# A change to a kernel

A Trainium2 kernel in raw Bass. Each change is traced through the code before it is run; then its result is given, and at the end why.

## The inputs

From the reference program:

~~~python
kernel_name = 'mk_gnn_preln_d1_gnn_r32_4f10e0'
_drawn_inputs = setup_inputs
def setup_inputs(seed: int=0):
    np.random.seed(seed)
    _w = jnp.asarray
    def _rec_inputs():
        import jax
        import jax.numpy as jnp
        _gk = jax.random.key(seed)
        x = -0.0003713 + 1 * jax.random.normal(jax.random.fold_in(_gk, 1), (50000, 256), jnp.float32)
        src = jax.random.randint(jax.random.fold_in(_gk, 2), (50000,), 0, 50000, jnp.int32)
        dst = jnp.minimum((50000 * jax.random.uniform(jax.random.fold_in(_gk, 3), (50000,)) ** 2.0).astype(jnp.int32), 49999)
        _o = jnp.argsort(dst, stable=True)
        src = src[_o]
        dst = dst[_o]
        edge_type_7 = jax.random.randint(jax.random.fold_in(_gk, 12), (50000,), 0, 7, jnp.int32)
        return (x, src, dst, edge_type_7)
    x, src, dst, edge_type_7 = _rec_inputs()
    def _L0_gnn_setup():
        import jax, jax.numpy as jnp
        import numpy as np
        N = 50000
        E = 350000
        IN_C = 256
        OUT_C = 256
        N_EDGE_TYPE = 7
        key = jax.random.key(seed)
        k1, k2, k3, k4 = jax.random.split(key, 4)
        x = jax.random.normal(k1, (N, IN_C), dtype=jnp.float32)
        edge_index = jax.random.randint(k2, (2, E), 0, N, dtype=jnp.int64)
        edge_type = jax.random.randint(k3, (E,), 0, N_EDGE_TYPE, dtype=jnp.int64)
        avg_degree = 7
        std = np.sqrt(2.0 / float(avg_degree * IN_C + avg_degree * OUT_C))
        a = np.sqrt(3.0) * std
        weights = jax.random.uniform(k4, (N_EDGE_TYPE * IN_C, OUT_C), dtype=jnp.float32, minval=-a, maxval=a)
        return {'x': x, 'edge_index': edge_index, 'edge_type': edge_type, 'weights': weights}
    _L0_gnn_all = _L0_gnn_setup()
    _L0_gnn_in = {k: v for k, v in _L0_gnn_all.items() if k in ('weights',)}
    del _L0_gnn_all
    return {'x': x, 'src': src, 'dst': dst, 'edge_type_7': edge_type_7, 'L0_gnn_weights': _L0_gnn_in['weights']}
def setup_inputs(seed=0):
    import zlib
    import numpy as np
    out = dict(_drawn_inputs(seed))
    spreads = {}
    factors = {}
    for name, (base, spread) in spreads.items():
        noise = np.random.default_rng([zlib.crc32(name.encode()), seed]).standard_normal(out[name].shape)
        drawn = base * np.exp(spread * noise) if base else spread * noise
        out[name] = jnp.asarray(drawn.astype(out[name].dtype))
    for name, factor in factors.items():
        out[name] = (out[name] * factor).astype(out[name].dtype)
    return out
~~~

## The kernel

This version passes the check below. Parts that the changes do not touch are left out, as marked.

~~~python
from contextlib import ExitStack
import concourse.bass as bass
from concourse import mybir
ALU = mybir.AluOpType
ACT = mybir.ActivationFunctionType
AX = mybir.AxisListType
F32 = mybir.dt.float32
F16 = mybir.dt.float16
I32 = mybir.dt.int32
P = 128
EPS = 1e-5
U = 4
R = 2 * U
AHEAD = 3
RS = 4
GROUPS = 4
WIN_P, WIN_R = 92, 2
WIN = WIN_P * WIN_R
ROW = 260
SENT = 65535
MASKED = 1024
def gnn_kernel(nc, x, src, dst, etype, weights, out):
    N, D = x.shape
    E = src.shape[0]
    T = weights.shape[0] // D
    KB = D // P
    EP = 125
    TILES = E // EP
    TG = TILES // GROUPS
    CH = (TG * EP + T * (P - 1)) // P
    NCH = GROUPS * CH
    SUP = 4 * P
    NS = -(-N // SUP)
    NB = 4 * NS
    LASTP = (N - (NS - 1) * SUP) // 4
    RB = TG // U
    CB = CH // U
    assert E == EP * TILES and TILES % (4 * U) == 0 and TG % U == 0 and CH % U == 0 and 4 * CH <= 512 and NB <= 512
    assert CB == RB + 1 and CH % R == 0 and (CB - AHEAD - 1) % 2 == 0 and NS % RS == 2 and E < SENT and N < SENT and T <= 8 and LASTP * 4 == N - (NS - 1) * SUP
    y_dram = nc.dram_tensor("y_by_position", (E + WIN, ROW), F32, kind="Internal").ap()
    with ExitStack() as ctx:
        def sb(name, shape, dt):
            return ctx.enter_context(nc.sbuf_tensor(name, shape, dt))
        def pb(name, shape, dt=F32):
            return ctx.enter_context(nc.psum_tensor(name, shape, dt))
        def sem(name):
            return ctx.enter_context(nc.semaphore(name))
# ... lines 48 to 52 left out
        zeros16 = sb("zeros16", [P, 512], F16)
# ... lines 54 to 59 left out
        W = sb("W", [P, KB, T, D], F32)
        epsc = sb("epsc", [P, 1], F32)
        src_i = sb("src_i", [P, TILES], I32)
        dst_i = sb("dst_i", [P, TILES], I32)
        typ_i = sb("typ_i", [P, TILES], I32)
        t_i = [sb(f"t_i{n}", [P, TILES], I32) for n in range(4)]
        typ_f = sb("typ_f", [P, TILES], F32)
        bucket_f = sb("bucket_f", [P, TILES + 1], F32)
        slot_lo = sb("slot_lo", [P, TILES], F32)
        slot_hi = sb("slot_hi", [P, TILES], F32)
        lows = sb("lows", [P, TILES, 2], F16)
        highs = sb("highs", [P, TILES], F32)
        keys = sb("keys", [P, TILES], F32)
        YW = RS * 4 * WIN_R * ROW
        space = sb("space", [P, max(YW, 2 * T * TILES + NCH * T)], F32)
        is_type = space[:, 0:T * TILES].rearrange("p (t j) -> p t j", t=T)
        run_type = space[:, T * TILES:2 * T * TILES].rearrange("p (t j) -> p t j", t=T)
        ctyp_w = space[:, 2 * T * TILES:2 * T * TILES + NCH * T].rearrange("p (g c t) -> p g c t", g=GROUPS, c=CH)
        yw = space[:, 0:YW].rearrange("p (n w c) -> p n w c", n=RS, w=4)
        tot = sb("tot", [P, 3, T * GROUPS], F32)
        tot_i = sb("tot_i", [P, 2, T * GROUPS], I32)
        nch = sb("nch", [P, GROUPS, T], F32)
        cend = sb("cend", [P, GROUPS, T], F32)
# ... lines 83 to 95 left out
        GW = 512
# ... lines 97 to 105 left out
        sub_f = sb("sub_f", [P, TILES], F32)
        is_sub = sb("is_sub", [P, TILES, 4], F16)
        hist = sb("hist", [P, 4], F32)
        oh = sb("oh", [P, U, NB], F16)
        HT = 2 * U
        ohs = oh[:, :, :].rearrange("p u b -> p (u b)").rearrange("p (n t s) -> p n t s", n=2, t=HT)
        junk = sb("junk", [P, NB], F16)
        pos4 = sb("pos4", [P, U], F32)
        pos4_i = sb("pos4_i", [P, 3, U], I32)
        ohhi = sb("ohhi", [P, U, CH], F16)
        ohlo = sb("ohlo", [P, U, P], F16)
        vals = sb("vals", [P, U, 4, CH], F16)
        m_i = sb("m_i", [P, 4, CH], I32)
        m2_i = sb("m2_i", [P, 6, CH], I32)
        dst_t = sb("dst_t", [P, NCH], I32)
        pos_t = sb("pos_t", [P, NCH], I32)
        key_t = sb("key_t", [P, NCH], F32)
        gidx = sb("gidx", [P, R], I32)
        sidx = sb("sidx", [P, R], I32)
        xg = sb("xg", [P, R, D], F32)
        st = sb("st", [P, R, 6], F32)
        mv = sb("mv", [P, R, 2], F32)
        nm = sb("nm", [P, R], F32)
        sd = sb("sd", [P, R], F32)
        rstd = sb("rstd", [P, R], F32)
        h = sb("h", [P, 4, D], F32)
        hT = sb("hT", [P, 4, D], F32)
        yb = sb("yb", [P, R, ROW], F32)
        xs = sb("xs", [P, RS, 4 * D], F32)
        ob = sb("ob", [P, 2, 4 * D], F32)
        ge = sb("ge", [P, 2, 4, WIN_R], F32)
        keym = sb("keym", [P, 2, 4, WIN_R], F16)
        key_i = sb("key_i", [P, 2, 2, 4, WIN_R], I32)
        local = sb("local", [P, 2, 4, WIN_R], F32)
        krow = sb("krow", [P, 2, 4 * WIN], F16)
        cnt = sb("cnt", [P, 2, 4 * WIN_R], F32)
        wgt = sb("wgt", [P, 2, 4 * WIN_R], F32)
# ... lines 143 to 145 left out
        pM = pb("pM", [P, 512])
# ... lines 147 to 164 left out
        s_pre = sem("s_pre")
        s_rank = sem("s_rank")
        s_run = sem("s_run")
        s_small = sem("s_small")
        s_hi = sem("s_hi")
        s_lo = sem("s_lo")
        s_val = sem("s_val")
        s_vala = sem("s_vala")
        s_perm = sem("s_perm")
        s_mread = sem("s_mread")
        s_tab = sem("s_tab")
        s_tabs = sem("s_tabs")
        s_gidx = sem("s_gidx")
        s_sidx = sem("s_sidx")
# ... lines 179 to 208 left out
        CONSTS = 9
        INITS = 10
        ADDV = (3,)
        ADDP = [w for w in range(4) if w not in ADDV]
        NA = 4 - len(ADDV)
        KEYS = 4
        LOADS = 80
        TABS = 8
        FIRST, MIDDLE, LAST = 1, 2, 3
        def schedule(eng, turn):
            NONE = (0, False, None, None, None)
            LONE = (CB - AHEAD - 1) // 2
            def plain(m, perm=MIDDLE):
                return [(m, True, perm, None, None), (m + 1, True, MIDDLE, None, None)]
            def seam(g, more):
                q = g * CB + 2 * LONE
                m = g * RB + 2 * RB
                first = (m, False, LAST, g + 1, None)
                turn(q, [first, (m, True, None, None, g + 1) if more else NONE])
                turn(q + 2, plain(m + 1, FIRST) if more else [NONE, NONE], tabs=g + 1)
            turn(0, plain(RB + AHEAD), first=True)
            with eng.Fori(1, LONE) as i:
                turn(i * 2, plain(i * 2 + RB + AHEAD))
            with eng.Fori(0, GROUPS - 2) as g:
                seam(g, True)
                with eng.Fori(0, LONE) as i:
                    turn(g * CB + CB + i * 2, plain(g * RB + 2 * RB + AHEAD + i * 2))
            seam(GROUPS - 2, False)
            with eng.Fori(0, CB // 2 - 1) as i:
                turn(i * 2 + (GROUPS - 1) * CB, [NONE, NONE])
            turn(GROUPS * CB - 2, [NONE, NONE], last=True)
        @block.sync
        def _(sp):
            sp.dma_start(src_i[0:EP, :], src.rearrange("(p j) -> p j", j=TILES)).then_inc(s_load, 16)
            sp.dma_start(typ_i[0:EP, :], etype.rearrange("(p j) -> p j", j=TILES)).then_inc(s_load, 16)
            sp.dma_start(dst_i[0:EP, :], dst.rearrange("(p j) -> p j", j=TILES)).then_inc(s_load, 16)
            wv = weights.rearrange("(t b p) n -> b p t n", b=KB, p=P)
            for b in range(KB):
                sp.dma_start(W[:, b, :, :], wv[b]).then_inc(s_w, 16)
            sp.wait_ge(s_zrow, 1)
            sp.dma_start(y_dram[E:E + WIN, :].rearrange("(p r) c -> p (r c)", r=WIN_R),
                         zrow[0:WIN_P, :]).then_inc(s_zst, 16)
            sp.wait_ge(s_zst, 16)
            for k in range(R):
                sp.wait_ge(s_sc[k], 16 * NCH // R)
            def load(s, j, first, parts=P):
                _, starts = nc.values_load_multi_w_load_instructions(
                    bstart_i[0:1, bass.ds(s * 4, 4)], engines=[mybir.EngineType.SP], min_val=0, max_val=E)
                if not first:
                    sp.wait_ge(s_fin, (s - RS + 1) * NA)
                    sp.wait_ge(s_finv, (s - RS + 1) * len(ADDV))
                sp.dma_start(xs[0:parts, j, :],
                             x[bass.ds(s * SUP, 4 * parts), :].rearrange("(p w) c -> p (w c)", w=4)
                             ).then_inc(s_win[j], 16)
                for w in range(4):
                    sp.dma_start(yw[0:WIN_P, j, w, :],
                                 y_dram[bass.ds(starts[w], WIN), :].rearrange("(p r) c -> p (r c)", r=WIN_R)
                                 ).then_inc(s_win[j], 16)
            for j in range(RS):
                load(j, j, True)
            with sp.Fori(1, NS // RS) as t:
                for j in range(RS):
                    load(t * RS + j, j, False)
            load(NS - 2, 0, False)
            load(NS - 1, 1, False, LASTP)
        def add_edge(pool, bk, e):
            steps = [0]
            def step(ins):
                steps[0] += 1
                ins.then_inc(s_ostep, 1)
                pool.wait_ge(s_ostep, steps[0])
            pool.dma_start(orow[0:1, :], y_dram[bass.ds(e, 1), :]).then_inc(s_oin, 16)
            pool.dma_start(okey[:, 0:1], y_dram[bass.ds(e, 1), D:D + 1].to_broadcast([P, 1])).then_inc(s_oin, 16)
            pool.wait_ge(s_oin, 32)
            step(pool.tensor_copy(okey_i[:, :], okey[:, 0:1]))
# ... lines 284 to 293 left out
            node = nc.s_assert_within((bk // 4) * SUP + bk % 4 + (key % P) * 4, 0, N - 1)
            pool.dma_start(out[bass.ds(node, 1), :], orow[0:1, 0:D], accum_op=ALU.add).then_inc(s_oout, 16)
            pool.wait_ge(s_oout, 16)
            for s in (s_oin, s_ostep, s_oout):
# ... lines 298 to 300 left out
        def _(pool):
            small = dict(allow_small_or_imprecise_dtypes=True)
            pool.iota(iota_b[:, :], [[1, NB]], base=0, channel_multiplier=0, **small).then_inc(s_const, 1)
            pool.iota(iota_f[:, :], [[1, P]], base=0, channel_multiplier=0, **small).then_inc(s_const, 1)
            pool.iota(rowidx[:, :], [[1, WIN_R]], base=0, channel_multiplier=WIN_R, **small).then_inc(s_const, 1)
            pool.wait_ge(s_init, INITS)
            for t, ones, pattern, base, mult, op in (
# ... lines 308 to 312 left out
                pool.affine_select(out=t[:, :], in_=ones[:, 0:P], pattern=pattern, compare_op=op, fill=0.0,
                                   base=base, channel_multiplier=mult).then_inc(s_const, 1)
            pool.memset(epsc[:, :], EPS).then_inc(s_const, 1)
            last_node = pool.to_reg(N - 1)
# ... lines 317 to 321 left out
            def gather(k, n, used=False):
                pool.wait_ge(s_start, 1)
                pool.wait_ge(s_gidx, n)
                if used:
                    pool.wait_ge(s_h, done)
                pool.indirect_dma_start(xg[:, k, :], None, x, bass.IndirectOffsetOnAxis(ap=gidx[:, k:k + 1], axis=0),
                                        bounds_check=last_node, oob_is_err=False).then_inc(s_gat[k], 16)
            def scatter(k):
                pool.wait_ge(s_start, 1)
                pool.wait_ge(s_sidx, done)
                pool.wait_ge(s_keys, done)
                pool.wait_ge(s_yb, done)
                pool.indirect_dma_start(y_dram[:, :], bass.IndirectOffsetOnAxis(ap=sidx[:, k:k + 1], axis=0),
                                        yb[:, k, :], None, bounds_check=last_edge, oob_is_err=False
                                        ).then_inc(s_sc[k], 16)
# ... lines 337 to 347 left out
            for n in range(2):
                pool.wait_ge(s_out[n], 16 * NS // 2)
            for k in range(R):
                pool.wait_ge(s_sc[k], 16 * NCH // R)
# ... lines 352 to 365 left out
        def _(v):
# ... lines 367 to 374 left out
            def link(ins):
                steps[0] += 1
                ins.then_inc(s_set, 1)
                v.wait_ge(s_set, steps[0])
            v.wait_ge(s_load, 48)
            S, Dn, Ty = src_i[0:EP, :], dst_i[0:EP, :], typ_i[0:EP, :]
            A, B, C, F = (t[0:EP, :] for t in t_i)
# ... lines 382 to 391 left out
            def count(i, first=False):
                for n in range(2):
                    if not first:
                        v.wait_ge(s_hmm, i * 2 + n - 1)
                    v.tensor_tensor(ohs[0:EP, n, :, :], iota_b[0:EP, 0:NS].unsqueeze(1).to_broadcast([EP, HT, NS]),
                                    super_h[0:EP, bass.ds((i * 2 + n) * HT, HT)].unsqueeze(2)
                                    .to_broadcast([EP, HT, NS]), ALU.is_equal).then_inc(s_hoh, 1)
            count(0, True)
            with v.Fori(1, TILES // (2 * HT)) as i:
                count(i)
            v.wait_ge(s_hmm, TILES // HT)
            v.tensor_copy(hist[0:NS, :], pP[0:NS, 0:4]).then_inc(s_hrow, 1)
            link(v.tensor_scalar(A, S, 2, P - 1, ALU.arith_shift_right, ALU.bitwise_and))
            link(v.tensor_scalar(B, Ty, 7, None, ALU.logical_shift_left))
            link(v.tensor_tensor(C, A, B, ALU.bitwise_or))
            link(v.tensor_copy(keys[0:EP, :], C))
            link(v.tensor_scalar(typ_f[0:EP, :], bucket_f[0:EP, 0:TILES], 1024.0, None, ALU.mult))
            v.wait_ge(s_init, INITS)
            link(v.tensor_tensor(gkey[0:EP, 0:TILES], typ_f[0:EP, :], C, ALU.add))
            link(v.tensor_scalar(bkey[:, :], iota_b[:, :], 1024.0, None, ALU.mult))
            link(v.tensor_scalar(A, Dn, SENT, None, ALU.bitwise_xor))
            link(v.tensor_scalar(B, A, 2047, None, ALU.bitwise_and))
            link(v.tensor_copy(lows[0:EP, :, 0], B))
            link(v.tensor_scalar(F, A, 11, 5, ALU.arith_shift_right, ALU.logical_shift_left))
            link(v.tensor_copy(highs[0:EP, :], F))
            link(v.tensor_copy(typ_f[0:EP, :], Ty))
            for t in range(T):
                v.tensor_scalar(is_type[0:EP, t, :], typ_f[0:EP, :], float(t), None, ALU.is_equal).then_inc(s_set, 1)
            steps[0] += T
            v.wait_ge(s_set, steps[0])
            for t in range(T):
                for g in range(GROUPS):
                    c = slice(g * TG, (g + 1) * TG)
                    v.tensor_tensor_scan(run_type[0:EP, t, c], onesf[0:EP, 0:TG], is_type[0:EP, t, c], 0.0,
                                         ALU.mult, ALU.add).then_inc(s_set, 1)
            steps[0] += T * GROUPS
            v.wait_ge(s_set, steps[0])
# ... lines 429 to 432 left out
            NTG = T * GROUPS
# ... lines 434 to 442 left out
            for t in range(T):
                v.tensor_tensor(run_type[0:EP, t, :].rearrange("p (g j) -> p g j", g=GROUPS),
                                run_type[0:EP, t, :].rearrange("p (g j) -> p g j", g=GROUPS),
                                slotbase[0:EP, t, :].unsqueeze(2).to_broadcast([EP, GROUPS, TG]),
                                ALU.add).then_inc(s_set, 1)
            steps[0] += T
            v.wait_ge(s_set, steps[0])
# ... lines 450 to 456 left out
            for g in range(GROUPS):
                v.tensor_tensor(ctyp_w[:, g, :, :], iota_f[:, 0:CH].unsqueeze(2).to_broadcast([P, CH, T]),
                                cend[:, g, :].unsqueeze(1).to_broadcast([P, CH, T]), ALU.is_ge).then_inc(s_set, 1)
            steps[0] += GROUPS
            v.wait_ge(s_set, steps[0])
# ... lines 462 to 473 left out
            link(v.tensor_copy(big_i[:, :], big[:, :]))
            v.tensor_tensor(blen[:, :], bcnt[:, :], bfit[:, :], ALU.mult).then_inc(s_start, 1)
            v.wait_ge(s_start, 1)
            def rank_hot(n, k, first=False):
                if not first:
                    v.wait_ge(s_run, n - U + 1)
                v.tensor_scalar(oh[0:EP, k, :], iota_b[0:EP, :], bucket_f[0:EP, bass.ds(n, 1)], None,
                                ALU.is_equal).then_inc(s_oh, 1)
            def rank_read(n, k):
                v.wait_ge(s_pre, n + 1)
                v.tensor_tensor_reduce(junk[0:EP, :], oh[0:EP, k, :], pP[0:EP, 0:NB], 1.0, 0.0, ALU.mult, ALU.add,
                                       pos4[0:EP, k:k + 1]).then_inc(s_rank, 1)
            def rank_split(m):
                v.wait_ge(s_rank, m * U + U)
                v.tensor_scalar(pos4_i[0:EP, 0, :], pos4[0:EP, :], -1.0, float(SENT), ALU.mult, ALU.add
                                ).then_inc(s_small, 1)
                v.wait_ge(s_small, m * 5 + 1)
                v.tensor_scalar(pos4_i[0:EP, 1, :], pos4_i[0:EP, 0, :], 2047, None, ALU.bitwise_and
                                ).then_inc(s_small, 1)
                v.tensor_scalar(pos4_i[0:EP, 2, :], pos4_i[0:EP, 0, :], 11, None, ALU.arith_shift_right
                                ).then_inc(s_small, 1)
                v.wait_ge(s_small, m * 5 + 3)
                v.tensor_copy(lows[0:EP, bass.ds(m * U, U), 1], pos4_i[0:EP, 1, :]).then_inc(s_small, 1)
                v.tensor_tensor(highs[0:EP, bass.ds(m * U, U)], highs[0:EP, bass.ds(m * U, U)],
                                pos4_i[0:EP, 2, :], ALU.add).then_inc(s_small, 1)
            def perm_hot(n, k, first):
                if not first:
                    v.wait_ge(s_perm, n - U + 1)
                v.tensor_scalar(ohhi[0:EP, k, :], iota_b[0:EP, 0:CH], slot_hi[0:EP, bass.ds(n, 1)], None,
                                ALU.is_equal).then_inc(s_hi, 1)
                v.tensor_scalar(ohlo[0:EP, k, :], iota_b[0:EP, 0:P], slot_lo[0:EP, bass.ds(n, 1)], None,
                                ALU.is_equal).then_inc(s_lo, 1)
            def perm_vals(n, k, small):
                if k == 0:
                    v.wait_ge(s_small, small)
                v.wait_ge(s_hi, n + 1)
                v.tensor_tensor(vals[0:EP, k, 0:2, :], ohhi[0:EP, k, :].unsqueeze(1).to_broadcast([EP, 2, CH]),
                                lows[0:EP, bass.ds(n, 1), :].rearrange("p a b -> p (a b)")
                                .unsqueeze(2).to_broadcast([EP, 2, CH]), ALU.mult).then_inc(s_val, 1)
            def tables(g):
                v.wait_ge(s_perm, (g + 1) * TG)
                v.tensor_copy(m_i[:, :, :].rearrange("p a c -> p (a c)"), pM[:, 0:4 * CH]).then_inc(s_tab, 1)
                n = g * TABS
                c = bass.ds(g * CH, CH)
                v.wait_ge(s_tab, n + 1)
                v.tensor_copy(key_t[:, c], m_i[:, 3, :]).then_inc(s_tab, 1)
                v.tensor_scalar(m2_i[:, 0, :], m_i[:, 2, :], 5, 11, ALU.arith_shift_right, ALU.logical_shift_left
                                ).then_inc(s_tab, 1)
                v.tensor_scalar(m2_i[:, 1, :], m_i[:, 2, :], 31, 11, ALU.bitwise_and, ALU.logical_shift_left
                                ).then_inc(s_tab, 1)
                v.wait_ge(s_tab, n + 4)
                v.tensor_tensor(m2_i[:, 2, :], m2_i[:, 0, :], m_i[:, 0, :], ALU.bitwise_or).then_inc(s_tab, 1)
                v.tensor_tensor(m2_i[:, 3, :], m2_i[:, 1, :], m_i[:, 1, :], ALU.bitwise_or).then_inc(s_tab, 1)
                v.wait_ge(s_tab, n + 6)
                v.tensor_scalar(dst_t[:, c], m2_i[:, 2, :], SENT, None, ALU.bitwise_xor).then_inc(s_tab, 1)
                v.tensor_scalar(pos_t[:, c], m2_i[:, 3, :], SENT, None, ALU.bitwise_xor).then_inc(s_tab, 1)
            stats_end = v.alloc_register("stats_count")
            v.reg_mov(stats_end, 0)
            def stats(q, k, b):
                j = b % 2 * U + k
                v.wait_ge(s_gat[j], q * (16 // 2) + (16 if b % 2 == 0 else 8))
                v.bn_stats(st[:, j, :], xg[:, j, :]).then_inc(s_st, 1)
            def means(q, b):
                v.reg_add(stats_end, stats_end, U)
# ... lines 538 to 543 left out
                j = b % 2 * U
                v.tensor_scalar(nm[:, j:j + U], mv[:, j:j + U, 0], -1.0, None, ALU.mult).then_inc(s_nm, 1)
            def inverse(q, b):
                v.wait_ge(s_sd, q + 1)
                j = b % 2 * U
                v.reciprocal(rstd[:, j:j + U], sd[:, j:j + U]).then_inc(s_rstd, 1)
            def batch(q, b, m, rank, perm, tab=None, first_rank=False, first_perm=False, last=False):
                if b is not None:
                    inverse(q, b)
                for k in range(U):
                    if b is not None and not (last and (b == 1 or k == U - 1)):
# ... lines 555 to 557 left out
                            means(q + 1, b + 1)
                        if k == U - 1:
                            stats(q + 2, 0, b)
                    if perm:
                        perm_hot((m - 1) * U + k, k, first_perm)
                    if rank:
                        rank_read(m * U + k, k)
                        rank_hot(m * U + k + 1, (k + 1) % U, first_rank and k + 1 < U)
                    if perm:
                        perm_vals((m - 1) * U + k, k, m * 5)
                if rank:
                    rank_split(m)
                if tab is not None:
                    tables(tab)
            rank_hot(0, 0, True)
            batch(None, None, 0, True, False, first_rank=True)
            batch(None, None, 1, True, True, first_perm=True)
            with v.Fori(2, RB) as m:
# ... lines 576 to 584 left out
            def turn(q, items, first=False, last=False, tabs=None):
                for b, (m, rank, perm, tab, _) in enumerate(items):
                    batch(q + b, b, m, rank, perm, tab, last=last)
            schedule(v, turn)
            def windows(s, j, waited, first=False):
                q, par = slice(0, WIN_P), j % 2
                v.wait_ge(s_win[j], waited)
                key = yw[q, j, :, :].rearrange("p w (r c) -> p w r c", r=WIN_R)[:, :, :, D]
                b4 = blen[q, bass.ds(s * 4, 4)].unsqueeze(2).to_broadcast([WIN_P, 4, WIN_R])
                r4 = rowidx[q, :].unsqueeze(1).to_broadcast([WIN_P, 4, WIN_R])
                v.tensor_tensor(ge[q, par, :, :], r4, b4, ALU.is_ge).then_inc(s_key, 1)
                v.tensor_copy(key_i[q, par, 0, :, :], key).then_inc(s_key, 1)
                v.wait_ge(s_key, s * KEYS + 2)
                v.scalar_tensor_tensor(keym[q, par, :, :], ge[q, par, :, :], float(MASKED), key, ALU.mult, ALU.max
                                       ).then_inc(s_key, 1)
                v.tensor_scalar(key_i[q, par, 1, :, :], key_i[q, par, 0, :, :], P - 1, None, ALU.bitwise_and
                                ).then_inc(s_key, 1)
                v.wait_ge(s_key, s * KEYS + 4)
                v.scalar_tensor_tensor(local[q, par, :, :], ge[q, par, :, :], float(P), key_i[q, par, 1, :, :],
                                       ALU.mult, ALU.add).then_inc(s_wgt, 1)
            def add_x(s, j, stores, parts=P):
                for w in ADDV:
                    v.wait_ge(s_sum, s * 4 + w + 1)
                    if w == ADDV[0] and stores is not None:
                        v.wait_ge(s_out[j % 2], stores)
                    v.tensor_tensor(ob[0:parts, j % 2, w * D:(w + 1) * D], pS[w][0:parts, 0:D],
                                    xs[0:parts, j, w * D:(w + 1) * D], ALU.add).then_inc(s_finv, 1)
            def selections(s, j, first=False, before=None):
                q, par = slice(0, WIN_P), j % 2
                v.wait_ge(s_krowh, s + 1)
                v.wait_ge(s_krow, s + 1)
                for w in range(4):
                    for r in range(WIN_R):
                        a = w * WIN_R + r
                        v.tensor_scalar(junkc[q, a, :], krow[q, par, w * WIN:(w + 1) * WIN],
                                        keym[q, par, w, r:r + 1], 0.0, ALU.is_equal, ALU.add,
                                        accum_out=cnt[q, par, a:a + 1]).then_inc(s_cnt, 1)
                v.wait_ge(s_cnt, s * 8 + 8)
                v.reciprocal(wgt[q, par, :], cnt[q, par, :]).then_inc(s_inv, 1)
                v.wait_ge(s_inv, s + 1)
                v.wait_ge(s_wgt, s + 1)
                if not first:
                    v.wait_ge(s_sum, s * 4 - 4)
                for w in range(4):
                    if w == 2 and before is not None:
                        before()
                    for r in range(WIN_R):
                        a = w * WIN_R + r
                        v.tensor_scalar(sel[q, par, a, :], iota_f[q, :], local[q, par, w, r:r + 1],
                                        wgt[q, par, a:a + 1], ALU.is_equal, ALU.mult).then_inc(s_sel, 1)
            windows(0, 0, LOADS)
            for j in range(RS):
                if j + 1 < RS:
                    windows(j + 1, j + 1, LOADS)
                else:
                    windows(RS, 0, 2 * LOADS)
                selections(j, j, j < 2, None if j < 1 else lambda: add_x(j - 1, j - 1, None if j < 3 else 16))
            with v.Fori(1, NS // RS) as t:
                for j in range(RS):
                    if j + 1 < RS:
                        windows(t * RS + j + 1, j + 1, t * LOADS + LOADS)
                    else:
                        windows(t * RS + RS, 0, t * LOADS + 2 * LOADS)
                    i = (j - 1) % RS
                    selections(t * RS + j, j, False,
                               lambda: add_x(t * RS + j - 1, i, t * 32 + (j - 1) // 2 * 16))
            windows(NS - 1, 1, (NS // RS + 1) * LOADS)
            full = NS // RS * 32
            selections(NS - 2, 0, False, lambda: add_x(NS - 3, RS - 1, full - 16))
            selections(NS - 1, 1, False, lambda: add_x(NS - 2, 0, full))
            add_x(NS - 1, 1, full, LASTP)
        @block.tensor
        def _(pe):
            def mm(o, a, b, **k):
                return pe.matmul(o, a, b, skip_group_check=True, **k)
            pe.wait_ge(s_const, CONSTS)
            pe.wait_ge(s_init, INITS)
            def count(i, first=False):
                for n in range(2):
                    pe.wait_ge(s_hoh, i * 2 + n + 1)
                    for k in range(HT):
                        t = mm(pP[0:NS, 0:4], ohs[0:EP, n, k, :],
                               is_sub[0:EP, bass.ds((i * 2 + n) * HT + k, 1), :].rearrange("p a b -> p (a b)"),
                               start=first and n == 0 and k == 0, stop=True)
                    t.then_inc(s_hmm, 1)
# ... lines 670 to 677 left out
            NTG = T * GROUPS
            pe.wait_ge(s_rowcnt, 1)
            mm(pM[:, 0:NTG], beforef[0:EP, :], tot[0:EP, 0, :], start=True, stop=True)
            mm(pM[:, NTG:2 * NTG], onesf[0:EP, 0:P], tot[0:EP, 0, :], start=True, stop=True).then_inc(s_base, 1)
            pe.wait_ge(s_start, 1)
            mm(pP[0:EP, 0:NB], onesf[0:1, 0:EP], bstart[0:1, :], start=True, stop=True)
            def rank_in_tile(n, k):
                pe.wait_ge(s_oh, n + 1)
                mm(pP[0:EP, 0:NB], before16[0:EP, 0:EP], oh[0:EP, k, :], start=False, stop=True).then_inc(s_pre, 1)
            def rank_rest(n, k):
                pe.wait_ge(s_rank, n + 1)
                mm(pP[0:EP, 0:NB], notbefore16[0:EP, 0:EP], oh[0:EP, k, :], start=False, stop=True
                   ).then_inc(s_run, 1)
            def permute(n, k):
                pe.wait_ge(s_lo, n + 1)
                pe.wait_ge(s_val, n + 1)
                pe.wait_ge(s_vala, n * 2 + 2)
                mm(pM[:, 0:4 * CH], ohlo[0:EP, k, :], vals[0:EP, k, :, :].rearrange("p a c -> p (a c)"),
                   start=False, stop=True).then_inc(s_perm, 1)
            def clear_slots(g=None):
                if g is not None:
                    pe.wait_ge(s_tab, g * TABS + 1)
                mm(pM[:, 0:4 * CH], zeros16[0:EP, 0:P], zeros16[0:EP, 0:4 * CH], start=True, stop=True)
            def transposes(c, j):
                pe.wait_ge(s_h, c + 1)
                for b in range(KB):
                    t = pe.transpose(pT[j % 2][:, b * P:(b + 1) * P], h[:, j % 4, b * P:(b + 1) * P], identf[:, :])
                t.then_inc(s_tp, 1)
            def product(c, j, typ, first):
                pe.wait_ge(s_hT, c + 1)
                if not first:
                    pe.wait_ge(s_yb, c - 1)
                for b in range(KB):
                    t = mm(pY[j % 2][:, 0:D], hT[:, j % 4, b * P:(b + 1) * P],
                           W[:, b, bass.ds(typ, 1), :].rearrange("p a d -> p (a d)"), start=b == 0, stop=b == KB - 1)
                t.then_inc(s_y, 1)
            def prep_tile(m, k, rank, perm):
                if rank:
                    rank_rest(m * U + k, k)
                    rank_in_tile(m * U + k + 1, (k + 1) % U)
                if perm and (perm != FIRST or k > 0):
                    permute((m - 1) * U + k - 1, (k - 1) % U)
                if perm == LAST and k == U - 1:
                    permute((m - 1) * U + k, k)
            def prep(m, rank, perm):
                for k in range(U):
                    prep_tile(m, k, rank, perm)
# ... lines 725 to 785 left out
            with pe.Fori(1, NS // RS) as t:
                for j in range(RS):
                    key_rows(t * RS + j + 1, (j + 1) % RS)
                    sums(t * RS + j, j)
            key_rows(NS - 1, 1)
            sums(NS - 2, 0)
            sums(NS - 1, 1, parts=LASTP)
        @block.scalar
        def _(act):
            act.wait_ge(s_const, CONSTS)
            def high_vals(n, k, small):
                if k == 0:
                    act.wait_ge(s_small, small)
                act.wait_ge(s_hi, n + 1)
                for a, t in ((2, highs), (3, keys)):
                    act.activation(vals[0:EP, k, a, :], ohhi[0:EP, k, :], ACT.Copy,
                                   scale=t[0:EP, bass.ds(n, 1)]).then_inc(s_vala, 1)
            def gather_index(c, j):
                act.activation(gidx[:, j:j + 1], dst_t[:, bass.ds(c, 1)], ACT.Copy).then_inc(s_gidx, 1)
            def scatter_index(c, j):
                act.activation(sidx[:, j:j + 1], pos_t[:, bass.ds(c, 1)], ACT.Copy).then_inc(s_sidx, 1)
                act.activation(yb[:, j, D:D + 1], key_t[:, bass.ds(c, 1)], ACT.Copy).then_inc(s_keys, 1)
            def deviation(q, b):
                act.wait_ge(s_mv, q * U + U)
                j = b % 2 * U
                act.activation(sd[:, j:j + U], mv[:, j:j + U, 1], ACT.Sqrt, bias=epsc[:, :]).then_inc(s_sd, 1)
            def centre(c, j, q):
                act.wait_ge(s_nm, q + 1)
                j = j % R
                act.activation(h[:, j % 4, :], xg[:, j, :], ACT.Relu, bias=nm[:, j:j + 1]).then_inc(s_h, 1)
            def transposed(c, j):
                act.wait_ge(s_tp, c + 1)
                act.activation(hT[:, j % 4, :], pT[j % 2][:, 0:D], ACT.Copy).then_inc(s_hT, 1)
            def evacuate(c, j, q):
                act.wait_ge(s_y, c + 1)
                act.wait_ge(s_rstd, q + 1)
                act.activation(yb[:, j, 0:D], pY[j % 2][:, 0:D], ACT.Copy, scale=rstd[:, j:j + 1]).then_inc(s_yb, 1)
            def prep(m):
                for k in range(U):
                    high_vals((m - 1) * U + k, k, m * 5)
            with act.Fori(1, RB + 1) as m:
                prep(m)
            act.wait_ge(s_tab, TABS)
            for j in range(R):
                gather_index(j, j)
            with act.Fori(1, AHEAD) as i:
# ... lines 832 to 836 left out
            def turn(q, items, first=False, last=False, tabs=None):
                if tabs is not None:
                    act.wait_ge(s_tab, tabs * TABS + TABS)
                for b, (m, _, perm, _, _) in enumerate(items):
                    for k in range(U):
                        j = b * U + k
                        c = q * U + j
                        if not last:
                            act.wait_ge(s_gat[j], q * 8 + 16)
                            gather_index(c + R, j)
                        if not first:
                            act.wait_ge(s_sc[j], q * 8)
                        scatter_index(c, j)
                        if perm:
                            high_vals((m - 1) * U + k, k, m * 5)
                        if not (last and j + 2 >= R):
                            if (j + 2) % U == 0:
                                deviation(q + (j + 2) // U, (j + 2) // U)
                            centre(c + 2, j + 2, q + (j + 2) // U)
                        if not (last and j + 1 >= R):
                            transposed(c + 1, j + 1)
                        evacuate(c, j, q + b)
            schedule(act, turn)
            def key_row(s, j, first=False):
                act.wait_ge(s_kbc, s + 1)
                if not first:
                    act.wait_ge(s_cnt, s * 8 - 8)
                for a in range(2):
                    t = act.activation(krow[0:WIN_P, j % 2, a * 2 * WIN:(a + 1) * 2 * WIN],
                                       pK[0:WIN_P, a, 0:2 * WIN], ACT.Copy)
                    t.then_inc(s_krowh, 1) if a == 0 else t.then_inc(s_krow, 1)
            def finish(s, j, stores, parts=P):
                for w in ADDP:
                    act.wait_ge(s_sum, s * 4 + w + 1)
                    if w == ADDP[0] and stores is not None:
                        act.wait_ge(s_out[j % 2], stores)
                    act.activation(ob[0:parts, j % 2, w * D:(w + 1) * D], pS[w][0:parts, 0:D], ACT.Copy
                                   ).then_inc(s_fin, 1)
                act.wait_ge(s_fin, (s + 1) * NA)
                act.wait_ge(s_finv, (s + 1) * len(ADDV))
                act.dma_start(out[bass.ds(s * SUP, 4 * parts), :].rearrange("(p w) c -> p (w c)", w=4),
                              ob[0:parts, j % 2, :]).then_inc(s_out[j % 2], 16)
            key_row(0, 0, True)
            for j in range(RS):
                key_row(j + 1, (j + 1) % RS, first=j < 1)
                finish(j, j, None if j < 2 else 16)
            with act.Fori(1, NS // RS) as t:
                for j in range(RS):
                    key_row(t * RS + j + 1, (j + 1) % RS)
                    finish(t * RS + j, j, t * 32 + j // 2 * 16)
            key_row(NS - 1, 1)
            finish(NS - 2, 0, NS // RS * 32)
            finish(NS - 1, 1, NS // RS * 32, LASTP)
            for n in range(2):
                act.wait_ge(s_out[n], 16 * NS // 2)
_INS = ["x", "src", "dst", "edge_type_7", "L0_gnn_weights"]
def kernel(**inputs):
    import numpy as _np
    import concourse.bacc as _bacc
# ... lines 896 to 899 left out
    for name in _INS:
        a = _np.ascontiguousarray(inputs[name])
        arrays[f"in_{name}_dram"] = a
        args.append(nc.dram_tensor(f"in_{name}_dram", a.shape, _mybir.dt.from_np(a.dtype), kind="ExternalInput").ap())
    shape = inputs["x"].shape
    args.append(nc.dram_tensor("out_0_dram", shape, _mybir.dt.float32, kind="ExternalOutput").ap())
# ... lines 906 to 909 left out
~~~

## The check

Each version is built for the chip and then run in the instruction-level simulator with its race detector on. The run must end, and the outputs must be finite and agree with the reference within bounds. A version can fail by a data race, a semaphore race, a deadlock, NaN or inf, wrong values, a read of memory that it has not written, or a refusal by the build. The simulator fills memory that was never written with NaN and refuses most reads of bytes that still belong to an earlier tile.

## Change 1, to the kernel above

~~~diff
--- before.py
+++ after.py
@@ -12,7 +12,7 @@
 U = 4
 R = 2 * U
 AHEAD = 3
-RS = 4
+RS = 6
 GROUPS = 4
 WIN_P, WIN_R = 92, 2
 WIN = WIN_P * WIN_R
@@ -35,7 +35,7 @@
     LASTP = (N - (NS - 1) * SUP) // 4
     RB = TG // U
     CB = CH // U
-    assert E == EP * TILES and TILES % (4 * U) == 0 and TG % U == 0 and CH % U == 0 and 4 * CH <= 512 and NB <= 512
+    assert E == EP * TILES and TILES % (4 * U) == 0 and TG % U == 0 and CH % U == 0 and 2 * CH <= 512 and NB <= 512
     assert CB == RB + 1 and CH % R == 0 and (CB - AHEAD - 1) % 2 == 0 and NS % RS == 2 and E < SENT and N < SENT and T <= 8 and LASTP * 4 == N - (NS - 1) * SUP
     y_dram = nc.dram_tensor("y_by_position", (E + WIN, ROW), F32, kind="Internal").ap()
     with ExitStack() as ctx:
@@ -67,9 +67,8 @@
         bucket_f = sb("bucket_f", [P, TILES + 1], F32)
         slot_lo = sb("slot_lo", [P, TILES], F32)
         slot_hi = sb("slot_hi", [P, TILES], F32)
-        lows = sb("lows", [P, TILES, 2], F16)
-        highs = sb("highs", [P, TILES], F32)
-        keys = sb("keys", [P, TILES], F32)
+        dst_key = sb("dst_key", [P, TILES], F32)
+        pos_key = sb("pos_key", [P, TILES], F32)
         YW = RS * 4 * WIN_R * ROW
         space = sb("space", [P, max(YW, 2 * T * TILES + NCH * T)], F32)
         is_type = space[:, 0:T * TILES].rearrange("p (t j) -> p t j", t=T)
@@ -111,27 +110,28 @@
         ohs = oh[:, :, :].rearrange("p u b -> p (u b)").rearrange("p (n t s) -> p n t s", n=2, t=HT)
         junk = sb("junk", [P, NB], F16)
         pos4 = sb("pos4", [P, U], F32)
-        pos4_i = sb("pos4_i", [P, 3, U], I32)
         ohhi = sb("ohhi", [P, U, CH], F16)
-        ohlo = sb("ohlo", [P, U, P], F16)
-        vals = sb("vals", [P, U, 4, CH], F16)
-        m_i = sb("m_i", [P, 4, CH], I32)
-        m2_i = sb("m2_i", [P, 6, CH], I32)
+        ohlo = sb("ohlo", [P, U, P], F32)
+        vals = sb("vals", [P, U, 2, CH], F32)
+        m_i = sb("m_i", [P, 2, CH], I32)
+        half_i = sb("half_i", [P, 2, CH], I32)
         dst_t = sb("dst_t", [P, NCH], I32)
         pos_t = sb("pos_t", [P, NCH], I32)
         key_t = sb("key_t", [P, NCH], F32)
+        XG, H, YB = R * D, 4 * D, R * ROW
+        rows = sb("rows", [P, max(XG + 2 * H + YB, RS * 4 * D)], F32)
+        xg = rows[:, 0:XG].rearrange("p (k c) -> p k c", k=R)
+        h = rows[:, XG:XG + H].rearrange("p (k c) -> p k c", k=4)
+        hT = rows[:, XG + H:XG + 2 * H].rearrange("p (k c) -> p k c", k=4)
+        yb = rows[:, XG + 2 * H:XG + 2 * H + YB].rearrange("p (k c) -> p k c", k=R)
+        xs = rows[:, 0:RS * 4 * D].rearrange("p (k c) -> p k c", k=RS)
         gidx = sb("gidx", [P, R], I32)
         sidx = sb("sidx", [P, R], I32)
-        xg = sb("xg", [P, R, D], F32)
         st = sb("st", [P, R, 6], F32)
         mv = sb("mv", [P, R, 2], F32)
         nm = sb("nm", [P, R], F32)
         sd = sb("sd", [P, R], F32)
         rstd = sb("rstd", [P, R], F32)
-        h = sb("h", [P, 4, D], F32)
-        hT = sb("hT", [P, 4, D], F32)
-        yb = sb("yb", [P, R, ROW], F32)
-        xs = sb("xs", [P, RS, 4 * D], F32)
         ob = sb("ob", [P, 2, 4 * D], F32)
         ge = sb("ge", [P, 2, 4, WIN_R], F32)
         keym = sb("keym", [P, 2, 4, WIN_R], F16)
@@ -169,7 +169,6 @@
         s_hi = sem("s_hi")
         s_lo = sem("s_lo")
         s_val = sem("s_val")
-        s_vala = sem("s_vala")
         s_perm = sem("s_perm")
         s_mread = sem("s_mread")
         s_tab = sem("s_tab")
@@ -213,7 +212,7 @@
         NA = 4 - len(ADDV)
         KEYS = 4
         LOADS = 80
-        TABS = 8
+        TABS = 6
         FIRST, MIDDLE, LAST = 1, 2, 3
         def schedule(eng, turn):
             NONE = (0, False, None, None, None)
@@ -404,16 +403,15 @@
             link(v.tensor_scalar(A, S, 2, P - 1, ALU.arith_shift_right, ALU.bitwise_and))
             link(v.tensor_scalar(B, Ty, 7, None, ALU.logical_shift_left))
             link(v.tensor_tensor(C, A, B, ALU.bitwise_or))
-            link(v.tensor_copy(keys[0:EP, :], C))
             link(v.tensor_scalar(typ_f[0:EP, :], bucket_f[0:EP, 0:TILES], 1024.0, None, ALU.mult))
             v.wait_ge(s_init, INITS)
             link(v.tensor_tensor(gkey[0:EP, 0:TILES], typ_f[0:EP, :], C, ALU.add))
             link(v.tensor_scalar(bkey[:, :], iota_b[:, :], 1024.0, None, ALU.mult))
-            link(v.tensor_scalar(A, Dn, SENT, None, ALU.bitwise_xor))
-            link(v.tensor_scalar(B, A, 2047, None, ALU.bitwise_and))
-            link(v.tensor_copy(lows[0:EP, :, 0], B))
-            link(v.tensor_scalar(F, A, 11, 5, ALU.arith_shift_right, ALU.logical_shift_left))
-            link(v.tensor_copy(highs[0:EP, :], F))
+            link(v.tensor_scalar(A, Dn, SENT, 5, ALU.bitwise_xor, ALU.logical_shift_left))
+            link(v.tensor_scalar(B, C, 31, None, ALU.bitwise_and))
+            link(v.tensor_tensor(dst_key[0:EP, :], A, B, ALU.add))
+            link(v.tensor_scalar(F, C, 5, None, ALU.arith_shift_right))
+            link(v.tensor_scalar(pos_key[0:EP, :], F, float(SENT * 32), None, ALU.add))
             link(v.tensor_copy(typ_f[0:EP, :], Ty))
             for t in range(T):
                 v.tensor_scalar(is_type[0:EP, t, :], typ_f[0:EP, :], float(t), None, ALU.is_equal).then_inc(s_set, 1)
@@ -483,19 +481,11 @@
                 v.wait_ge(s_pre, n + 1)
                 v.tensor_tensor_reduce(junk[0:EP, :], oh[0:EP, k, :], pP[0:EP, 0:NB], 1.0, 0.0, ALU.mult, ALU.add,
                                        pos4[0:EP, k:k + 1]).then_inc(s_rank, 1)
-            def rank_split(m):
+            def rank_pieces(m):
                 v.wait_ge(s_rank, m * U + U)
-                v.tensor_scalar(pos4_i[0:EP, 0, :], pos4[0:EP, :], -1.0, float(SENT), ALU.mult, ALU.add
-                                ).then_inc(s_small, 1)
-                v.wait_ge(s_small, m * 5 + 1)
-                v.tensor_scalar(pos4_i[0:EP, 1, :], pos4_i[0:EP, 0, :], 2047, None, ALU.bitwise_and
-                                ).then_inc(s_small, 1)
-                v.tensor_scalar(pos4_i[0:EP, 2, :], pos4_i[0:EP, 0, :], 11, None, ALU.arith_shift_right
-                                ).then_inc(s_small, 1)
-                v.wait_ge(s_small, m * 5 + 3)
-                v.tensor_copy(lows[0:EP, bass.ds(m * U, U), 1], pos4_i[0:EP, 1, :]).then_inc(s_small, 1)
-                v.tensor_tensor(highs[0:EP, bass.ds(m * U, U)], highs[0:EP, bass.ds(m * U, U)],
-                                pos4_i[0:EP, 2, :], ALU.add).then_inc(s_small, 1)
+                c = bass.ds(m * U, U)
+                v.scalar_tensor_tensor(pos_key[0:EP, c], pos4[0:EP, :], -32.0, pos_key[0:EP, c], ALU.mult, ALU.add
+                                       ).then_inc(s_small, 1)
             def perm_hot(n, k, first):
                 if not first:
                     v.wait_ge(s_perm, n - U + 1)
@@ -503,30 +493,21 @@
                                 ALU.is_equal).then_inc(s_hi, 1)
                 v.tensor_scalar(ohlo[0:EP, k, :], iota_b[0:EP, 0:P], slot_lo[0:EP, bass.ds(n, 1)], None,
                                 ALU.is_equal).then_inc(s_lo, 1)
-            def perm_vals(n, k, small):
-                if k == 0:
-                    v.wait_ge(s_small, small)
-                v.wait_ge(s_hi, n + 1)
-                v.tensor_tensor(vals[0:EP, k, 0:2, :], ohhi[0:EP, k, :].unsqueeze(1).to_broadcast([EP, 2, CH]),
-                                lows[0:EP, bass.ds(n, 1), :].rearrange("p a b -> p (a b)")
-                                .unsqueeze(2).to_broadcast([EP, 2, CH]), ALU.mult).then_inc(s_val, 1)
             def tables(g):
                 v.wait_ge(s_perm, (g + 1) * TG)
-                v.tensor_copy(m_i[:, :, :].rearrange("p a c -> p (a c)"), pM[:, 0:4 * CH]).then_inc(s_tab, 1)
+                v.tensor_copy(m_i[:, :, :].rearrange("p a c -> p (a c)"), pM[:, 0:2 * CH]).then_inc(s_tab, 1)
                 n = g * TABS
                 c = bass.ds(g * CH, CH)
                 v.wait_ge(s_tab, n + 1)
-                v.tensor_copy(key_t[:, c], m_i[:, 3, :]).then_inc(s_tab, 1)
-                v.tensor_scalar(m2_i[:, 0, :], m_i[:, 2, :], 5, 11, ALU.arith_shift_right, ALU.logical_shift_left
+                v.tensor_scalar(dst_t[:, c], m_i[:, 0, :], 5, SENT, ALU.arith_shift_right, ALU.bitwise_xor
                                 ).then_inc(s_tab, 1)
-                v.tensor_scalar(m2_i[:, 1, :], m_i[:, 2, :], 31, 11, ALU.bitwise_and, ALU.logical_shift_left
+                v.tensor_scalar(pos_t[:, c], m_i[:, 1, :], 5, SENT, ALU.arith_shift_right, ALU.bitwise_xor
                                 ).then_inc(s_tab, 1)
-                v.wait_ge(s_tab, n + 4)
-                v.tensor_tensor(m2_i[:, 2, :], m2_i[:, 0, :], m_i[:, 0, :], ALU.bitwise_or).then_inc(s_tab, 1)
-                v.tensor_tensor(m2_i[:, 3, :], m2_i[:, 1, :], m_i[:, 1, :], ALU.bitwise_or).then_inc(s_tab, 1)
-                v.wait_ge(s_tab, n + 6)
-                v.tensor_scalar(dst_t[:, c], m2_i[:, 2, :], SENT, None, ALU.bitwise_xor).then_inc(s_tab, 1)
-                v.tensor_scalar(pos_t[:, c], m2_i[:, 3, :], SENT, None, ALU.bitwise_xor).then_inc(s_tab, 1)
+                v.tensor_scalar(half_i[:, 0, :], m_i[:, 0, :], 31, None, ALU.bitwise_and).then_inc(s_tab, 1)
+                v.tensor_scalar(half_i[:, 1, :], m_i[:, 1, :], 31, 5, ALU.bitwise_and, ALU.logical_shift_left
+                                ).then_inc(s_tab, 1)
+                v.wait_ge(s_tab, n + 5)
+                v.tensor_tensor(key_t[:, c], half_i[:, 0, :], half_i[:, 1, :], ALU.add).then_inc(s_tab, 1)
             stats_end = v.alloc_register("stats_count")
             v.reg_mov(stats_end, 0)
             def stats(q, k, b):
@@ -563,10 +544,8 @@
                     if rank:
                         rank_read(m * U + k, k)
                         rank_hot(m * U + k + 1, (k + 1) % U, first_rank and k + 1 < U)
-                    if perm:
-                        perm_vals((m - 1) * U + k, k, m * 5)
                 if rank:
-                    rank_split(m)
+                    rank_pieces(m)
                 if tab is not None:
                     tables(tab)
             rank_hot(0, 0, True)
@@ -638,7 +617,7 @@
                     windows(j + 1, j + 1, LOADS)
                 else:
                     windows(RS, 0, 2 * LOADS)
-                selections(j, j, j < 2, None if j < 1 else lambda: add_x(j - 1, j - 1, None if j < 3 else 16))
+                selections(j, j, j < 2, None if j < 1 else lambda: add_x(j - 1, j - 1, None if j < 3 else 16 * ((j - 1) // 2)))
             with v.Fori(1, NS // RS) as t:
                 for j in range(RS):
                     if j + 1 < RS:
@@ -647,9 +626,9 @@
                         windows(t * RS + RS, 0, t * LOADS + 2 * LOADS)
                     i = (j - 1) % RS
                     selections(t * RS + j, j, False,
-                               lambda: add_x(t * RS + j - 1, i, t * 32 + (j - 1) // 2 * 16))
+                               lambda: add_x(t * RS + j - 1, i, t * (RS * 8) + (j - 1) // 2 * 16))
             windows(NS - 1, 1, (NS // RS + 1) * LOADS)
-            full = NS // RS * 32
+            full = NS // RS * (RS * 8)
             selections(NS - 2, 0, False, lambda: add_x(NS - 3, RS - 1, full - 16))
             selections(NS - 1, 1, False, lambda: add_x(NS - 2, 0, full))
             add_x(NS - 1, 1, full, LASTP)
@@ -690,14 +669,13 @@
                    ).then_inc(s_run, 1)
             def permute(n, k):
                 pe.wait_ge(s_lo, n + 1)
-                pe.wait_ge(s_val, n + 1)
-                pe.wait_ge(s_vala, n * 2 + 2)
-                mm(pM[:, 0:4 * CH], ohlo[0:EP, k, :], vals[0:EP, k, :, :].rearrange("p a c -> p (a c)"),
+                pe.wait_ge(s_val, n * 2 + 2)
+                mm(pM[:, 0:2 * CH], ohlo[0:EP, k, :], vals[0:EP, k, :, :].rearrange("p a c -> p (a c)"),
                    start=False, stop=True).then_inc(s_perm, 1)
             def clear_slots(g=None):
                 if g is not None:
                     pe.wait_ge(s_tab, g * TABS + 1)
-                mm(pM[:, 0:4 * CH], zeros16[0:EP, 0:P], zeros16[0:EP, 0:4 * CH], start=True, stop=True)
+                mm(pM[:, 0:2 * CH], zeros16[0:EP, 0:P], zeros16[0:EP, 0:2 * CH], start=True, stop=True)
             def transposes(c, j):
                 pe.wait_ge(s_h, c + 1)
                 for b in range(KB):
@@ -793,13 +771,13 @@
         @block.scalar
         def _(act):
             act.wait_ge(s_const, CONSTS)
-            def high_vals(n, k, small):
+            def values(n, k, m):
                 if k == 0:
-                    act.wait_ge(s_small, small)
+                    act.wait_ge(s_small, m)
                 act.wait_ge(s_hi, n + 1)
-                for a, t in ((2, highs), (3, keys)):
+                for a, t in ((0, dst_key), (1, pos_key)):
                     act.activation(vals[0:EP, k, a, :], ohhi[0:EP, k, :], ACT.Copy,
-                                   scale=t[0:EP, bass.ds(n, 1)]).then_inc(s_vala, 1)
+                                   scale=t[0:EP, bass.ds(n, 1)]).then_inc(s_val, 1)
             def gather_index(c, j):
                 act.activation(gidx[:, j:j + 1], dst_t[:, bass.ds(c, 1)], ACT.Copy).then_inc(s_gidx, 1)
             def scatter_index(c, j):
@@ -822,7 +800,7 @@
                 act.activation(yb[:, j, 0:D], pY[j % 2][:, 0:D], ACT.Copy, scale=rstd[:, j:j + 1]).then_inc(s_yb, 1)
             def prep(m):
                 for k in range(U):
-                    high_vals((m - 1) * U + k, k, m * 5)
+                    values((m - 1) * U + k, k, m)
             with act.Fori(1, RB + 1) as m:
                 prep(m)
             act.wait_ge(s_tab, TABS)
@@ -848,7 +826,7 @@
                             act.wait_ge(s_sc[j], q * 8)
                         scatter_index(c, j)
                         if perm:
-                            high_vals((m - 1) * U + k, k, m * 5)
+                            values((m - 1) * U + k, k, m)
                         if not (last and j + 2 >= R):
                             if (j + 2) % U == 0:
                                 deviation(q + (j + 2) // U, (j + 2) // U)
@@ -879,14 +857,14 @@
             key_row(0, 0, True)
             for j in range(RS):
                 key_row(j + 1, (j + 1) % RS, first=j < 1)
-                finish(j, j, None if j < 2 else 16)
+                finish(j, j, None if j < 2 else 16 * (j // 2))
             with act.Fori(1, NS // RS) as t:
                 for j in range(RS):
                     key_row(t * RS + j + 1, (j + 1) % RS)
-                    finish(t * RS + j, j, t * 32 + j // 2 * 16)
+                    finish(t * RS + j, j, t * (RS * 8) + j // 2 * 16)
             key_row(NS - 1, 1)
-            finish(NS - 2, 0, NS // RS * 32)
-            finish(NS - 1, 1, NS // RS * 32, LASTP)
+            finish(NS - 2, 0, NS // RS * (RS * 8))
+            finish(NS - 1, 1, NS // RS * (RS * 8), LASTP)
             for n in range(2):
                 act.wait_ge(s_out[n], 16 * NS // 2)
 _INS = ["x", "src", "dst", "edge_type_7", "L0_gnn_weights"]
~~~

### Trace

1. The hunks in order.
- `RS` 4 to 6: sizes of `xs`, `yw`, `space`; `s_win[j]`; trips `NS // RS`.
- Assert on `2 * CH`.
- `lows`, `highs`, `keys` replaced by fp32 `dst_key`, `pos_key`.
- `pos4_i`, `m2_i` removed; `ohlo`, `vals` fp32; `m_i`, `half_i` [P,2,CH]; `xg`, `h`, `hT`, `yb` and `xs` become views of one tensor `rows`.
- `s_vala` removed; `TABS` 8 to 6.
- Vector setup builds the two keys.
- `rank_pieces`: one `s_small` increment per m.
- `perm_vals` removed; `tables` rewritten.
- `add_x` store counts on `s_out`.
- `permute`, `clear_slots`: `pM[:, 0:2 * CH]`, `s_val`.
- `values` on ScalarE; `finish` store counts.

2. Constants. TILES 400, TG 100, CH = (12500 + 889) // 128 = 104, NCH 416, NS 98, RB 25, CB 26. 98 % 6 = 2, so the assert holds, with NS // RS = 16. XG 2048, H 1024, YB 2080: the first-phase views end at 6176, `xs` at 6144, and `rows` has 6176 columns.

3. Space per partition. `space` grows from 8320 to 12480 words (+16640 B). The four tensors (6176 + 4096 words) become 6176 (-16384 B). `lows` goes (-1600), `ohlo` +1024, `vals` stays 3328 B, `m_i`, `m2_i` and `pos4_i` (4208 B) become 1664 B. The net is a decrease of 2864 B. The lines that declare `s_win` are left out; the diff does not touch them, so their length is not visible.

4. Is the packing exact? C = type << 7 | 7 bits, at most 895. `dst_key` = (65535 - dst) * 32 + (C & 31), below 2^21. `pos_key` = 2097120 + (C >> 5), and `rank_pieces` subtracts 32 * pos, so it also stays below 2^21 + 32. Both are exact in fp32. In `tables`, `>> 5` then `xor SENT` returns dst and pos, and the low pieces rebuild C. An empty slot holds 0 after `clear_slots`, giving 65535, beyond `bounds_check`. The fp32 matmul has both operands fp32 and 208 output columns, inside one bank. The adds of two int32 inputs into fp32 go through the fp32 ALU below 2^24, and the bitwise instructions keep int32 on both sides.

5. `s_small`, `s_val`. `values(n, k, m)` reads tiles (m-1)*4..(m-1)*4+3 and waits `s_small >= m`, which is `rank_pieces(m-1)`: for m = 1, columns 0..3 after the first increment. `dst_key` was finished under `link` before any `rank_pieces`. `pos4` is rewritten by `rank_read(m*4+4, 0)` after `rank_pieces(m)` read it, on the same engine; the old first split instruction was followed by waits that are now gone, so this write-after-read is a candidate. `rank_read(4, 0)` waits `s_pre >= 5`, which does not pass through `s_small`. It rests on the strict FIFO order of the VectorE queue and remains a possible finding. `permute(n)` waits `s_val >= 2n + 2`, now incremented only by ScalarE, twice per tile. `vals` slot k is rewritten after `s_hi >= n + 1`, and `perm_hot` waited `s_perm >= n - 3`. `ohhi` slot k is rewritten after the same `s_perm` wait, which follows `values(n - 4)`. These close.

6. `s_tab`. Six increments per group: copy, four scalars, add. `n + 1`, `n + 5` and ScalarE's `tabs * 6 + 6` match. `clear_slots` waits `g * 6 + 1`, the copy out of `pM`.

7. `s_out` counts. Slot j % 2 receives a store of 16 for each s of that parity, so before s is written into `ob` the count must be 16 * (s // 2). `finish(4)` waits 32, `finish(5)` 32; t = 1, j = 0 (s = 6) waits 48; t = 15, j = 5 (s = 95) waits 720 + 32 = 752 = 16 * 47; s = 96 and 97 wait 768. `add_x(5)` (t = 1, j = 0) waits 48 - 16 = 32, `add_x(95)` waits 752. All agree. `s_win`: slot 0 gets s = 96 as its 17th load, `windows(96, 0, 15*80 + 160)` = 1360; slot 1 at s = 97 waits 17 * 80 = 1360.

8. The overlay: who last touches the bytes that the first `xs` loads write? `xs[j]` covers columns 1024j..1024j+1023: j = 0, 1 is `xg`, j = 2 is `h`, j = 3 is `hT`, j = 4, 5 is `yb` (4096..6143). The loads with `first` True wait on `sp.wait_ge(s_sc[k], 16 * NCH // R)` = 832 for each k, that is 52 scatters per slot, all 416 chunks.
- Readers. `scatter` waits `s_yb`, so chunk 415's scatter follows `evacuate(415)`, then `s_y`, `product`, `s_hT`, `transposed`, `s_tp`, `transposes`, `s_h`, `centre`, `s_nm`, and the statistics on `xg`. `evacuate` also waits `s_rstd`. Since these counters are cumulative per engine, all earlier reads of `xg`, `h`, `hT` precede it. Reads of `yb` are the scatters themselves, complete at 832.
- Writers. Could a gather land in `xg` with no consumer? `gather_index(c + R, j)` is skipped when `last`, so indices stop at chunk 415; the last turn has q = 102, c = 408..415. Every gather up to 415 is waited by `stats` on `s_gat[j]`. `centre(c + 2)` and `transposed(c + 1)` are skipped past R in the last turn. The lines that call `gather` and `scatter` and set `done` are left out.
By the printed lines the chain orders all first-phase accesses before the loads.

9. The overlay in the second phase. `add_edge` uses `orow` and `okey`, not `rows`. `xs` slot j is reloaded after `s_fin >= (s - 5) * 3` and `s_finv >= s - 5`, i.e. `finish(s - 6)` and `add_x(s - 6)`; for s = 6 these are 3 and 1. TensorE's reads in `sums` are left out; `s_fin` follows `s_sum`, which covers them. The last load fills 84 partitions and `add_x` reads `0:parts`.

10. `yw` now covers 12480 words of `space`, still over `is_type`, `run_type`, `ctyp_w`, whose readers finish under `link` before `s_start`, on which every `scatter` waits. Each new word is written by the load of slot 4 or 5 before `windows` reads it at `s_win[j] >= 80`.

11. Neighbours on the engines. In `yb`, columns 257..259 of each row are scattered; their initialisation is left out, and the view keeps the name `yb`. In `tables(g + 1)` the rewrite of `m_i` and `half_i` follows `s_perm >= (g + 2) * 100`, far behind, though within `tables(g)` the last add has no VectorE wait after it; the later VectorE waits on its own `s_rank` increments cover it, as those instructions come later in its FIFO. The `s_rank` increments after `rank_pieces(m)` likewise cover its read only from `rank_read(m*4+4, 0)` onward, which leaves that one instruction as noted in step 5.

12. Weighing. Counts, packing and space all agree. The riskiest new access is the DMA into `xs` over `xg`, `h`, `hT`, `yb`, closed by `sp.wait_ge(s_sc[k], 16 * NCH // R)` through the chain of step 8. The same-engine write-after-read on `pos4[:, 0]` is possible but not shown to fail: the Trainium skill page "VectorE: DVE Perf Modes" warns about read-after-write between consecutive VectorE instructions, and this is a write after a read with `rank_hot` traffic in order on one queue. A build refusal of a new dtype combination is a smaller risk. The forecast is a pass.

Verdict before the run: it passes the check (chance of passing: 66 in 100).

### Result

The version failed with a data race.

~~~text
RaceCondition: Single-core race (core 0)
WRITE(pos4) without proper synchronization with prior op READ(pos4) which is DVE instruction #172, but this WRITE is only synchronized with DVE instructions through #171.
Prior Instruction I-1569 : DVE TensorScalarPtr wait:S[s_rank]>=4 out=[dt.float32@pos_key_set:[[400, 125], [1, 4]]] in=[dt.float32@pos4_set:[[4, 125], [1, 4]], -32, dt.float32@pos_key_set:[[400, 125], [1, 4]]] op0=AluOpType.mult reverse0=False op1=AluOpType.add reverse1=False apply_transpose=False is_tensor_scalar_addr=False is_scalar_tensor_tensor=True is_tensor_tensor_scan=False negate_second_output=False  update:S[s_small]++1
Current Instruction I-1573 : DVE TENSOR_TENSOR_REDUCE wait:S[s_pre]>=5 out=[dt.float16@junk_set:[[392, 125], [1, 392]], dt.float32@pos4_set:[[4, 125], [1, 1]]] in=[dt.float16@oh_set:[[1568, 125], [1, 392]], dt.float32@pP_set:[[512, 125], [1, 392]], 0, 1] isa_opcode=174 verify=True op_name=TENSOR_TENSOR_REDUCE rd1_en=True subdim=0 shape=CustomDveShape.TTSS imm2=0.0 row=1 perf_max=0 stateful=False 
~~~

## Trying a fix

Step 5 of the trace named this fault. `rank_pieces(0)`, instruction #172, reads `pos4` and increments `s_small`; `rank_read(4, 0)` rewrites it after `s_pre>=5`, which orders it only through #171. Queue order is not enough, so the rewrite needs a wait on `s_small`.

~~~diff
--- before.py
+++ after.py
@@ -543,4 +543,6 @@
                         perm_hot((m - 1) * U + k, k, first_perm)
                     if rank:
+                        if k == 0 and not first_rank:
+                            v.wait_ge(s_small, m)
                         rank_read(m * U + k, k)
                         rank_hot(m * U + k + 1, (k + 1) % U, first_rank and k + 1 < U)
~~~

Before batch m overwrites `pos4`, `s_small >= m` certifies `rank_pieces(m - 1)`, at the seams too, since m counts ranked batches. The increment is already queued ahead on VectorE, so the wait cannot deadlock, and the first batch skips it. It adds no space or count. The remaining risk is a second fault hidden by this early one, in the `rows` overlay, the new dtypes or the left-out second-phase lines. A pass is more likely. Chance of passing: 76 in 100.

The patched version passed the check.

The run confirms that the `s_small` wait orders the rewrite of `pos4`, and that no later fault was hidden behind it; the patched version was not run on a chip. The patch cures the fault. It keeps the whole change. The code for batches 2 to 27 is among the lines left out after `with v.Fori(2, RB) as m:`, so that the wait stands in those batches too rests on the run and not on printed lines.

## Why change 1 failed

The deciding rule comes from the message: a write after a read on VectorE is not ordered by queue order alone; it needs a wait or an explicit drain that covers the read. In the passing kernel, `v.wait_ge(s_small, m * 5 + 1)` in `rank_split` followed the read of `pos4`. The change removed it.

Harm on a chip is not settled. The Trainium skill page "PSUM — Partial Sum Buffer" calls the VectorE queue strict FIFO. "VectorE: DVE Perf Modes" says an instruction that is not held can start early, but it measures stale data only for a read after a write.

The trace in hindsight. Step 5 named the exact pair and saw that `s_pre >= 5` "does not pass through `s_small`". Step 12 then ranked it "possible but not shown to fail". It assumed that queue order satisfies the race detector, and it closed on the absence of a rule for a write after a read.

Following `s_pre` back ends at `rank_hot(4, 0)`, ahead of the read, so the gap exists on every schedule. The deleted self-wait on `s_small` was the printed sign. Step 12 also cites "`rank_hot` traffic", but the instructions between the pair belong to `perm_hot`.

Step 3 is miscounted. The old `space` was max(8320, 5600 + 2912) = 8512 words, so it grows by 15872 B and the net decrease is 3632 B. Five tensors merge into `rows`, not four.

The last add of `tables`, raised in step 11, stands unchanged in the patched version, which passed.

To carry over. When a change shortens a VectorE sequence and drops its waits on the engine's own semaphore, check each buffer that the remaining instruction reads. The next VectorE write to it needs a wait whose chain reaches that reader or a compute instruction queued after it on VectorE, or an explicit drain between the two, since the race detector does not accept queue order alone. Such a wait may stand anywhere between the reader and the write.
